# A change to a kernel

A Trainium2 kernel in raw Bass. Each change is traced through the code before it is run; then its result is given, and at the end why.

## The inputs

From the reference program:

~~~python
kernel_name = 'mk_decoder_preln_d1_seqx_r8_b2b85b'
~~~

The reference program's inputs, by name, type and shape:

~~~text
x: float32 [32, 56, 256]
ctx_2048: float32 [32, 1500, 256]
mask_BxS2_ik0: int32 [32, 1500]
L0_attn_W_kvd: float32 [256, 64]
L0_attn_b_kvd: float32 [64]
L0_attn_W_ku: float32 [64, 2048]
L0_attn_b_ku: float32 [2048]
L0_attn_W_vu: float32 [64, 2048]
L0_attn_b_vu: float32 [2048]
L0_attn_W_kr: float32 [64, 1024]
L0_attn_b_kr: float32 [1024]
L0_attn_W_qd: float32 [256, 192]
L0_attn_b_qd: float32 [192]
L0_attn_W_qu: float32 [192, 2048]
L0_attn_b_qu: float32 [2048]
L0_attn_W_qr: float32 [192, 1024]
L0_attn_b_qr: float32 [1024]
L0_attn_W_o: float32 [2048, 256]
L0_attn_b_o: float32 [256]
L0_xattn_Wq: float32 [256, 256]
L0_xattn_bq: float32 [256]
L0_xattn_Wk: float32 [256, 256]
L0_xattn_bk: float32 [256]
L0_xattn_Wv: float32 [256, 256]
L0_xattn_bv: float32 [256]
L0_xattn_Wo: float32 [256, 256]
L0_xattn_bo: float32 [256]
L0_xattn_ln_gamma: float32 [256]
L0_xattn_ln_beta: float32 [256]
L0_xattn_residual_scale: float32 []
L0_ffn_w_gating: float32 [2, 256, 1024]
L0_ffn_w_linear: float32 [1024, 256]
~~~

## The kernel

This version passes the check below. Parts that the changes do not touch are left out, as marked.

~~~python
from contextlib import ExitStack
import numpy as np
import concourse.bass as bass
from concourse import mybir
F32 = mybir.dt.float32
F32R = mybir.dt.float32r
BF16 = mybir.dt.bfloat16
FP8 = mybir.dt.float8e4
I32 = mybir.dt.int32
ACT = mybir.ActivationFunctionType
ALU = mybir.AluOpType
AX_X = mybir.AxisListType.X
P = 128
B, S, H = 32, 56, 256
KT = H // P
PAIRS = B // 2
T = 2 * S
SUP = 4
PPS = PAIRS // SUP
N = PPS * T
NH = 16
HD, RD, KVC, QC = 128, 64, 64, 192
HR = RD // 2
A_SCALE = 1.0 / float(np.sqrt(HD + RD))
QUADS = NH // 4
PPR = 2
ROUNDS = PAIRS // PPR
NR = PPR * T
UNITS = PPR * QUADS
# ... lines 30 to 32 left out
TILES = CL // TK
CHUNKS = 3
CK = CL // CHUNKS
# ... lines 36 to 46 left out
def build(nc, d, out):
    with ExitStack() as ctx:
        banks = ctx.enter_context(nc.psum_tensor("banks", [P, 8, 512], F32))
        bank = [banks[:, i, :] for i in range(8)]
        X = ctx.enter_context(nc.sbuf_tensor("X", [T, PAIRS, H], F32))
# ... lines 52 to 58 left out
    def sb(name, shape, dt=F32):
        return stack.enter_context(nc.sbuf_tensor(f"{tag}_{name}", shape, dt))
    def sem(name):
        return stack.enter_context(nc.semaphore(f"{tag}_{name}"))
# ... lines 63 to 70 left out
def norm_vector(nc, dve, n, rows):
# ... lines 72 to 76 left out
    dve.wait_ge(n["aggregated"], PAIRS)
    nc.vector.tensor_scalar(n["var"][:, :], n["mv"][:, :, 1], EPS, None, ALU.add).then_inc(n["var_ready"], 1)
    dve.wait_ge(n["sd_ready"], 1)
    nc.vector.reciprocal(n["rstd"][:, :], n["sd"][:, :]).then_inc(n["rstd_ready"], 1)
# ... lines 81 to 87 left out
def transpose_rows(nc, pe, XN, ident, bank, xn_ready, bank_read, turned):
    n = 0
    for s in range(SUP):
        pe.wait_ge(xn_ready, PPS * (s + 1))
        for kt in range(KT):
# ... lines 93 to 97 left out
            mm.then_inc(turned, 1)
            n += 1
def transpose_copies(nc, act, XT, bank, bank_read, turned):
    for n in range(SUP * KT):
        s, kt = n // KT, n % KT
        act.wait_ge(turned, n + 1)
        nc.scalar.activation(XT[:, kt, s * N:(s + 1) * N], bank[n % 4][:, 0:N], ACT.Copy).then_inc(bank_read, 1)
def latent_attention(nc, d, mem):
    bank, X, DL, ident, banks = mem
    with ExitStack() as stack:
        sb, sem = tools(nc, stack, "la")
        WD = sb("WD", [P, KT, H])
        bD = sb("bD", [P, 2])
        Aq = [[sb(f"Aq{i}{part}", [P, NH, P], F32R) for i in range(2)] for part in ("high", "low")]
        U = [sb(f"U{i}", [P, NH]) for i in range(2)]
        BQ = sb("BQ", [P, NH])
        CC = sb("CC", [T, NH])
        WKR = [sb(f"WKR{part}", [P, NH * RD], F32R) for part in ("high", "low")]
        AqS = [[sb(f"AqS{i}{part}", [P, NH * RD], F32R) for i in range(2)] for part in ("high", "low")]
        WKS = [sb(f"WKS{part}", [P, NH * RD], F32R) for part in ("high", "low")]
        BKR = sb("BKR", [P, NH // 2])
        BQS = sb("BQS", [P, NH // 2])
        BKS = sb("BKS", [P, NH // 2])
        WVO = sb("WVO", [P, NH // 2, H])
        OB = sb("OB", [T, H])
        COS = sb("COS", [P, S])
        SIN = sb("SIN", [P, S])
        MASK = sb("MASK", [T, T])
        XT = sb("XT", [P, KT, B * S])
# ... lines 127 to 129 left out
def fold_weights(nc, d, mem, la):
    bank, X, DL, ident, banks = mem
    XT, WD, bD, Aq, AqS, U, BQ, CC, WKR, WKS, BKR, BQS, BKS, WVO, OB, COS, SIN, MASK = la
    ATTN_LOADS = 16
    with ExitStack() as stack:
        sb, sem = tools(nc, stack, "fw")
# ... lines 136 to 154 left out
        xn_ready, turned, bank_read = sem("xn_ready"), sem("turned"), sem("bank_read")
# ... lines 156 to 158 left out
        with nc.Block() as block:
            @block.sync
            def _(sp):
# ... lines 162 to 172 left out
                sp.dma_start(bD[:, :], d["b_d"]).then_inc(attn_in, 16)
# ... lines 174 to 177 left out
                sp.dma_start(BKR[:, :], d["b_kr"]).then_inc(attn_in, 16)
                sp.dma_start(COS[:, :], d["cos"]).then_inc(attn_in, 16)
                sp.dma_start(SIN[:, :], d["sin"]).then_inc(attn_in, 16)
                sp.dma_start(MASK[:, :], d["mask_add"]).then_inc(attn_in, 16)
# ... lines 182 to 187 left out
                sp.dma_start(KRW[P - KVC:P, :], d["W_kr"]).then_inc(attn_in, 16)
                sp.wait_ge(attn_in, 16 * ATTN_LOADS)
            @block.gpsimd
            def _(pool):
# ... lines 192 to 196 left out
                nc.gpsimd.tensor_tensor(PROD[:, :], BQU[:, :], KUA[:, :, KVC], ALU.mult).then_inc(prod_ready, 1)
                nc.gpsimd.tensor_copy(BVB[:, :, :], BVU[:, :].unsqueeze(2).to_broadcast([P, NH, T])).then_inc(bvb_ready, 1)
                for i, (high, low, whole) in enumerate(((Aq[0][0], Aq[1][0], AW[0]), (Aq[0][1], Aq[1][1], AW[1]))):
                    pool.wait_ge(high_ready, i + 1)
                    nc.gpsimd.tensor_tensor(low[:, :, :], whole[:, :, :], high[:, :, :], ALU.subtract).then_inc(low_ready, 1)
                pool.wait_ge(high_ready, 3)
                nc.gpsimd.tensor_tensor(WKR[1][:, :], KRW[:, :], WKR[0][:, :], ALU.subtract).then_inc(low_ready, 1)
            @block.vector
            def _(dve):
# ... lines 206 to 210 left out
                for j in range(QUADS):
                    for i, rows in enumerate((P, QC - P)):
# ... lines 213 to 216 left out
                        nc.vector.tensor_copy(U[i][0:rows, 4 * j:4 * j + 4].rearrange("p (a b) -> p a b", b=2), a[:, :, :, KVC]).then_inc(qa_read, 1)
# ... lines 218 to 225 left out
                nc.vector.tensor_copy(CC[:, :], bank[6][0:T, 0:NH]).then_inc(small_read, 1)
                dve.wait_ge(small_done, 3)
                nc.vector.tensor_tensor(OB[:, :], bank[7][0:T, 0:H], BO[:, :], ALU.add).then_inc(small_read, 1)
            @block.scalar
            def _(act):
                norm_scalar(nc, act, n1)
                transpose_copies(nc, act, XT, bank, bank_read, turned)
                act.wait_ge(qa_read, 2 * QUADS)
                act.wait_ge(attn_in, 16 * ATTN_LOADS)
                for i in range(2):
                    nc.scalar.activation(Aq[0][i][:, :, :], AW[i][:, :, :], ACT.Copy).then_inc(high_ready, 1)
                nc.scalar.activation(WKR[0][:, :], KRW[:, :], ACT.Copy).then_inc(high_ready, 1)
                for part in range(2):
# ... lines 239 to 241 left out
                    for half in range(2):
                        other = slice((1 - half) * HR, (2 - half) * HR)
                        for i in range(2):
                            dst = AqS[part][i][:, :].rearrange("p (k b a r) -> p k b a r", b=2, a=2, r=HR)
                            for b in range(2):
                                cols = slice(b * RD + other.start, b * RD + other.stop)
                                nc.scalar.activation(dst[:, :, b, half, :], Aq[part][i][:, b::2, cols], ACT.Copy)
                        w = [t[part][:, :].rearrange("p (h a r) -> p h a r", a=2, r=HR) for t in (WKS, WKR)]
                        mm = nc.scalar.activation(w[0][:, :, half, :], w[1][:, :, 1 - half, :], ACT.Copy)
                mm.then_inc(swapped_ready, 1)
                for i in range(NH // 4):
                    act.wait_ge(vo_done, i + 1)
                    nc.scalar.activation(WVO[:, 2 * i:2 * i + 2, :],
                                         bank[i % 4][:, 0:2 * H].rearrange("p (a n) -> p a n", a=2), ACT.Copy).then_inc(vo_read, 1)
            @block.tensor
            def _(pe):
                pe.wait_ge(fold_in, 16 * 7)
                for j in range(QUADS):
                    for i, rows in enumerate((slice(0, P), slice(P, QC))):
                        if j:
                            pe.wait_ge(qa_read, 2 * j - 1 + i)
                        for q in range(4):
                            h = 4 * j + q
                            mm = nc.tensor.matmul(bank[4 + i][0:rows.stop - rows.start, q * (KVC + 1):(q + 1) * (KVC + 1)],
                                                  QUT[:, h, rows], KUA[:, h, :], start=True, stop=True)
                        mm.then_inc(qa_done, 1)
                for h in range(NH):
                    lo = (1 - h % 2) * RD
                    mm = nc.tensor.matmul(bank[6][lo:lo + KVC, h // 2:h // 2 + 1], KUA[:, h, 0:KVC], BQU[:, h:h + 1],
# ... lines 271 to 281 left out
                transpose_rows(nc, pe, XN, ident, bank, xn_ready, bank_read, turned)
                pe.wait_ge(bank_read, SUP * KT)
                for i in range(NH // 4):
                    for a in range(2):
                        for half in range(2):
                            h = 4 * i + 2 * a + half
                            mm = nc.tensor.matmul(bank[i % 4][half * KVC:(half + 1) * KVC, a * H:(a + 1) * H],
                                                  VUT[:, h, :], WO[:, h, :], start=True, stop=True)
                    mm.then_inc(vo_done, 1)
def latent_loop(nc, mem, la):
    bank, X, DL, ident, banks = mem
    XT, WD, bD, Aq, AqS, U, BQ, CC, WKR, WKS, BKR, BQS, BKS, WVO, OB, COS, SIN, MASK = la
    S_BANK, T_BANK, Z_BANK, O_BANK = 4, 5, 6, 7
    PER_SLOT = 5
    C_TILES, TURNED, CONSTS = 0, 2 + PER_SLOT, 3 + PER_SLOT
    TILES_ = 4 + PER_SLOT * UNITS
    READS = TILES_ - 2
    assert TILES_ % 4 == 0
    def place(k, kind):
        return 2 + PER_SLOT * k + kind + (2 if k else 0)
    query_at = {place(k, q): 2 * k + q for k in range(UNITS) for q in range(2)}
    with ExitStack() as stack:
        sb, sem = tools(nc, stack, "ll")
        C = [sb(f"C{i}", [P, NR]) for i in range(2)]
        CP = [[sb(f"C{i}{part}", [P, NR], F32R) for i in range(2)] for part in ("high", "low")]
        Q = [sb(f"Q{i}", [P, NH, NR]) for i in range(2)]
        K = [sb(f"K{i}", [P, NH, NR]) for i in range(2)]
        QR = [sb(f"QR{i}", [P, NR]) for i in range(2)]
# ... lines 310 to 316 stand in the diff
        PE_ = [sb(f"PE{i}", [T, 4, T]) for i in range(2)]
        SUM = [sb(f"SUM{i}", [T, 4]) for i in range(2)]
        RI = [sb(f"RI{i}", [T, 4]) for i in range(2)]
        PN = [sb(f"PN{i}", [T, 4, T]) for i in range(2)]
        PT = [sb(f"PT{i}", [T, 4, T]) for i in range(2)]
        ZZ = [sb(f"ZZ{i}", [P, NH // 2, T]) for i in range(2)]
        TO = [sb(f"TO{i}", [T, H]) for i in range(2)]
# ... lines 324 to 330 stand in the diff
            body(0, 0, True, False, False)
            body(1, 1, True, True, False)
            with eng.Fori(1, ROUNDS // 2) as i:
                body(i * 2, 0, True, True, True)
                body(i * 2 + 1, 1, True, True, True)
            body(ROUNDS, 0, False, True, True)
        def rope_rows(h):
            return slice(0, RD) if h % 2 == 0 else slice(RD, P)
        def latent_rows(h):
            return slice(RD, P) if h % 2 == 0 else slice(0, RD)
        def by_seq(table, rows):
            return table[rows, :].unsqueeze(1).to_broadcast([rows.stop - rows.start, NR // S, S])
        def seqs(ap):
            return ap.rearrange("p (b s) -> p b s", s=S)
        def heads(ap):
            return ap.rearrange("p (h t) -> p h t", h=4)
        with nc.Block() as block:
            @block.tensor
            def _(pe):
                def split_products(dst, stationary, moving, tiles):
                    for n, i in enumerate(tiles):
                        for a, c in ((0, 0), (0, 1), (1, 0)):
                            mm = nc.tensor.matmul(dst, stationary(a, i), moving(c, i), start=(n == 0 and a == c),
                                                  stop=(n == len(tiles) - 1 and a == 1))
                    return mm
                def await_bank(r, tile, first):
                    old, at = (r, tile - 4) if tile >= 4 else (r - 1, tile - 4 + TILES_)
# ... lines 358 to 364 stand in the diff
                        pe.wait_ge(abs_ready, old * NH + query_at[at] + 1)
                def project_latents(r, par, first):
                    for m in range(2):
                        await_bank(r, C_TILES + m, first)
                        for kt in range(KT):
                            mm = nc.tensor.matmul(bank[m][:, 0:NR], WD[:, kt, m * P:(m + 1) * P],
                                                  XT[:, kt, bass.ds(r * NR, NR)], start=(kt == 0), stop=(kt == KT - 1))
                        mm.then_inc(c_done, 1)
                def token_rows(r, par, first):
                    await_bank(r, TURNED, first)
                    for p in range(PPR):
                        mm = nc.tensor.transpose(bank[TURNED % 4][0:T, p * P:(p + 1) * P], C[1][:, p * T:(p + 1) * T], ident[:, :])
                    mm.then_inc(tile_done, 1)
                    await_bank(r, CONSTS, first)
                    for p in range(PPR):
                        for i in range(2):
                            mm = nc.tensor.matmul(bank[CONSTS % 4][0:T, p * NH:(p + 1) * NH], C[i][:, p * T:(p + 1) * T],
                                                  U[i][:, :], start=(i == 0), stop=(i == 1))
                    mm.then_inc(tile_done, 1)
                def tile(r, k, kind, first):
                    at = place(k, kind)
                    await_bank(r, at, first)
                    dst = bank[at % 4]
                    def latents(c, i):
                        return CP[c][i][:, :]
                    if kind < 2:
                        mm = split_products(dst[:, 0:NR], lambda a, i: Aq[a][i][:, 2 * k + kind, :], latents, (0, 1))
                    elif kind == 2:
                        mm = split_products(dst[:, 0:NR], lambda a, i: AqS[a][i][:, k * P:(k + 1) * P], latents, (0, 1))
                    else:
                        w = WKR if kind == 3 else WKS
                        mm = split_products(dst[:, 0:NR], lambda a, i: w[a][:, k * P:(k + 1) * P], latents, (1,))
                    mm.then_inc(tile_done, 1)
                def scores(par, u, k):
                    p, j = k // QUADS, k % QUADS
                    for q in range(4):
                        h = 4 * j + q
                        mm = nc.tensor.matmul(bank[S_BANK][0:T, q * T:(q + 1) * T], Q[1 - par][:, h, p * T:(p + 1) * T],
                                              K[1 - par][:, h, p * T:(p + 1) * T], start=True, stop=True)
                    mm.then_inc(s_done, 1)
                def transposes(u, k):
                    pe.wait_ge(pn_ready, u + 1)
                    for q in range(4):
                        mm = nc.tensor.transpose(bank[T_BANK][0:T, q * T:(q + 1) * T], PN[k % 2][:, q, :], ident[0:T, 0:T])
                    mm.then_inc(t_done, 1)
                def values(par, u, k):
                    pe.wait_ge(pt_ready, u + 1)
                    for half in range(2):
# ... lines 413 to 419 stand in the diff
                                              start=(m == 0), stop=(m == NH // 2 - 1))
                    mm.then_inc(o_done, 1)
                def round_(r, par, project, attend, older):
                    first = not attend
                    if project:
                        project_latents(r, par, first)
# ... lines 426 to 432 stand in the diff
                        if attend:
                            if before:
# ... lines 435 to 465 stand in the diff
                        pe.wait_ge(pt_ready, u)
                        transposes(u, UNITS - 1)
# ... lines 468 to 474 stand in the diff
                def probabilities(u, k):
                    act.wait_ge(nmax_ready, u + 1)
                    for q in range(4):
                        ex = nc.scalar.activation(PE_[k % 2][:, q, :], SC[k % 2][:, q, :], ACT.Exp,
                                                  bias=NM[k % 2][:, q:q + 1], scale=A_SCALE, accum_out=SUM[k % 2][:, q:q + 1])
                    ex.then_inc(exp_done, 1)
                def turned(u, k):
                    act.wait_ge(t_done, u + 1)
                    nc.scalar.activation(PT[k % 2][:, :, :], heads(bank[T_BANK][0:T, 0:4 * T]), ACT.Copy).then_inc(pt_ready, 1)
                def latent_half(r, par, k, q):
                    h = 2 * k + q
                    rows = latent_rows(h)
                    at = place(k, q)
                    act.wait_ge(tile_done, r * READS + at - 1)
# ... lines 489 to 517 stand in the diff
                        turned(u, UNITS - 1)
                rounds(act, round_)
            @block.vector
            def _(dve):
                def cosines(r, k, kind, dst, rows, bias):
                    at = place(k, kind)
                    dve.wait_ge(tile_done, r * READS + at - 1)
                    return nc.vector.scalar_tensor_tensor(out=seqs(dst), in0=seqs(bank[at % 4][rows, 0:NR]), scalar=bias[rows, :],
                                                          in1=by_seq(COS, rows), op0=ALU.add, op1=ALU.mult)
                def sines(r, k, kind, dst, bias):
                    at = place(k, kind)
# ... lines 529 to 543 stand in the diff
                    nc.vector.tensor_copy(ZZ[p][:, 2 * j:2 * j + 2, :], bank[Z_BANK][:, 0:2 * T].rearrange("p (a t) -> p a t", a=2)).then_inc(z_ready, 1)
                def residual(pair, p):
                    dve.wait_ge(o_done, pair + 1)
                    nc.vector.tensor_tensor(TO[p][:, :], bank[O_BANK][0:T, 0:H], OB[:, :], ALU.add).then_inc(o_read, 1)
                    dve.wait_ge(o_read, pair + 1)
# ... lines 549 to 597 stand in the diff
                        if q:
                            pool.wait_ge(rope_ready, before + 1)
                        rows = rope_rows(h)
# ... lines 601 to 633 stand in the diff
    with ExitStack() as stack:
        sb, sem = tools(nc, stack, "xa")
        WO = sb("WO", [P, KT, H])
        WK, WV = ([sb(f"{w}{part}", [P, KT, H], F32R) for part in ("high", "low")] for w in ("WK", "WV"))
        bq, bk, bv = (sb(b, [P, KT]) for b in ("bq", "bk", "bv"))
        BO = sb("BO", [T, H])
        RS = sb("RS", [T, 1])
        QT = [sb(f"QT{part}", [P, KT, B * S], F32R) for part in ("high", "low")]
        D8 = sb("D8", [P, HPT])
        D4 = sb("D4", [P, 4])
        SCL = sb("SCL", [TK, B * TILES])
        BIA = sb("BIA", [TK, B * TILES])
        xa = (WK, WV, WO, bk, bv, BO, RS, QT, D8, D4, SCL, BIA)
        cross_queries(nc, d, mem, xa, bq)
        cross_loop(nc, d, mem, xa)
def cross_queries(nc, d, mem, xa, bq):
    bank, X, DL, ident, banks = mem
    WK, WV, WO, bk, bv, BO, RS, QT, D8, D4, SCL, BIA = xa
    with ExitStack() as stack:
        sb, sem = tools(nc, stack, "xq")
        XN = sb("XN", [T, PAIRS, H])
        XT = sb("XT", [P, KT, B * S])
# ... lines 656 to 663 left out
        xn_ready, turned, bank_read = sem("xn_ready"), sem("turned"), sem("bank_read")
        q_done, q_high, q_read = sem("q_done"), sem("q_high"), sem("q_read")
        mask_step, rs_step, high_ready, low_ready = sem("mask_step"), sem("rs_step"), sem("high_ready"), sem("low_ready")
        with nc.Block() as block:
            @block.sync
            def _(sp):
# ... lines 670 to 673 left out
                sp.dma_start(MI[:, :], d["mask"]).then_inc(mask_in, 16)
                sp.wait_ge(w_in, 16 * 11)
            @block.vector
            def _(dve):
                norm_vector(nc, dve, n2, X)
                for g in range(PAIRS):
# ... lines 680 to 683 left out
                nc.vector.tensor_scalar(BO[:, :], BO0[:, :], RS[:, 0:1], None, ALU.mult).then_inc(rs_step, 1)
                for n in range(SUP * KT):
                    s, m = n // KT, n % KT
                    at = slice(s * N, (s + 1) * N)
                    dve.wait_ge(q_high, n + 1)
                    nc.vector.scalar_tensor_tensor(out=QT[1][:, m, at], in0=bank[4 + n % 4][:, 0:N], scalar=bq[:, m:m + 1],
                                                   in1=QT[0][:, m, at], op0=ALU.add, op1=ALU.subtract).then_inc(q_read, 1)
            @block.gpsimd
            def _(pool):
# ... lines 693 to 697 left out
                nc.gpsimd.tensor_scalar(SCL[:, :], AT[:, :], 1.0 / float(np.sqrt(XD)), None, ALU.mult).then_inc(mask_step, 1)
                nc.gpsimd.tensor_scalar(BIA[:, :], AT[:, :], CLIP, -CLIP, ALU.mult, ALU.add).then_inc(mask_step, 1)
                for i, (parts, whole) in enumerate(((WK, WK0), (WV, WV0))):
                    pool.wait_ge(high_ready, i + 1)
                    nc.gpsimd.tensor_tensor(parts[1][:, :, :], whole[:, :, :], parts[0][:, :, :], ALU.subtract).then_inc(low_ready, 1)
            @block.scalar
            def _(act):
                act.wait_ge(w_in, 16 * 11)
                for parts, whole in ((WK, WK0), (WV, WV0)):
                    nc.scalar.activation(parts[0][:, :, :], whole[:, :, :], ACT.Copy).then_inc(high_ready, 1)
                norm_scalar(nc, act, n2)
                transpose_copies(nc, act, XT, bank, bank_read, turned)
                for n in range(SUP * KT):
                    s, m = n // KT, n % KT
                    act.wait_ge(q_done, n + 1)
                    nc.scalar.activation(QT[0][:, m, s * N:(s + 1) * N], bank[4 + n % 4][:, 0:N], ACT.Identity,
                                         bias=bq[:, m:m + 1]).then_inc(q_high, 1)
# ... lines 715 to 727 left out
def cross_loop(nc, d, mem, xa):
    bank, X, DL, ident, banks = mem
    WK, WV, WO, bk, bv, BO, RS, QT, D8, D4, SCL, BIA = xa
    KV_BANK, O_BANK, D_BANK = (4, 5), 6, 7
# ... lines 732 to 734 left out
    with ExitStack() as stack:
        sb, sem = tools(nc, stack, "xl")
# ... lines 737 to 758 left out
        s_done, exp_done, clipped, summed = sem("s_done"), sem("exp_done"), sem("clipped"), sem("summed")
        pv_done, den_done, o_read, d_read, post = (sem(s) for s in ("pv_done", "den_done", "o_read", "d_read", "post"))
# ... lines 761 to 772 left out
        with nc.Block() as block:
            @block.sync
            def _(sp):
                def load(b):
                    return sp.dma_start(CTX[:, :, :], d["ctxT"][bass.ds(b, 1), :, :].rearrange("b (k p) n -> p (b k) n", p=P))
                def pair(g, first, last):
# ... lines 779 to 786 left out
            def _(pool):
                nc.gpsimd.memset(ONES[:, :], 1.0).then_inc(ones_ready, 1)
                def pair(g, first, last):
                    for j in range(2):
                        b = g * 2 + j
                        if not first:
                            pool.wait_ge(s_done, g * 2 * TILES - 2 * TILES + (j + 1) * TILES)
                            pool.wait_ge(exp_done, g * 2 * TILES - 2 * TILES + (j + 1) * TILES)
# ... lines 795 to 800 left out
                        at = bass.ds(g * 2 * TILES + j * TILES, TILES)
                        nc.gpsimd.tensor_copy(SCB[j][:, :], SCL[:, at])
                        nc.gpsimd.tensor_copy(BIB[j][:, :], BIA[:, at]).then_inc(mb_ready, 1)
                pairs(pool, pair)
            @block.tensor
            def _(pe):
# ... lines 807 to 826 left out
                def project(g):
# ... lines 828 to 837 left out
                def pair(g, first, last):
                    for j in range(2):
# ... lines 840 to 842 left out
                        before = not (first and j == 0)
# ... lines 844 to 859 left out
                        for t in range(TILES):
# ... lines 861 to 865 left out
                            if t >= 2 or before:
                                pe.wait_ge(exp_done, n - 1)
# ... lines 868 to 874 left out
                            mm.then_inc(s_done, 1)
                            if t >= LAG:
                                if t == LAG and before:
                                    pe.wait_ge(o_read, b)
# ... lines 879 to 888 left out
            def _(act):
                def high_piece(b, j, i):
                    return nc.scalar.activation(piece(CH[j], i), piece(CTX, i), ACT.Copy).then_inc(ctx_high, 1)
                def pair(g, first, last):
                    for j in range(2):
                        b = g * 2 + j
                        for i in range(KS):
                            c, m = i // KT, i % KT
                            act.wait_ge(k_done, b * KS + i + 1)
                            nc.scalar.activation(KH[:, m, c * CK:(c + 1) * CK], bank[KV_BANK[m]][:, 0:CK], ACT.Identity,
                                                 bias=bk[:, m:m + 1]).then_inc(kh_ready, 1)
                        act.wait_ge(mb_ready, b + 1)
                        for t in range(TILES):
                            n = g * 2 * TILES + j * TILES + t
                            act.wait_ge(v_done, n + 1)
                            nc.scalar.activation(V[t % PR][:, :], bank[KV_BANK[t % 2]][0:TK, 0:H], ACT.Copy).then_inc(v_ready, 1)
                            act.wait_ge(s_done, n + 1)
# ... lines 906 to 912 left out
                            nc.scalar.activation(PB[t % PR][:, :, :], banks[0:TK, sb0:sb0 + KT, 0:QW], ACT.Exp,
                                                 scale=SCB[j][:, t:t + 1], bias=BIB[j][:, t:t + 1]).then_inc(exp_done, 1)
# ... lines 915 to 924 left out
            def _(dve):
                def clip_and_sum(b, j, n, t):
                    dve.wait_ge(exp_done, n + 1)
                    pt = PB[t % PR][:, :, :]
                    nc.vector.tensor_scalar(pt, pt, E_HI, E_LO, ALU.min, ALU.max).then_inc(clipped, 1)
                    if t >= 1:
# ... lines 931 to 934 left out
                        nc.vector.tensor_tensor(ACC[j][:, :, :], prev[:, :, :], pt, ALU.add).then_inc(summed, 1)
                diag4 = D4[:, :].unsqueeze(2).to_broadcast([P, 4, S])
                def read_output(b):
# ... lines 938 to 941 left out
                    mm.then_inc(o_read, 1)
                def normalize_output(b, j):
# ... lines 944 to 947 left out
                    dve.wait_ge(o_read, b + 1)
                    nc.vector.tensor_reduce(OR[:, :, :], OM[:, :, :, :].rearrange("p k h s -> p k s h"), AX_X, ALU.add).then_inc(post, 1)
                    dve.wait_ge(d_read, b + 1)
                    nc.vector.tensor_reduce(DR[:, :, :], DM[:, :, :, :].rearrange("p k h s -> p k s h"), AX_X, ALU.add).then_inc(post, 1)
                    dve.wait_ge(post, b * POST + 2)
                    nc.vector.scalar_tensor_tensor(out=DE[:, :, :], in0=DR[:, :, :], scalar=1e-8, in1=DR[:, :, :],
                                                   op0=ALU.mult, op1=ALU.add).then_inc(post, 1)
                    dve.wait_ge(post, b * POST + 3)
                    nc.vector.reciprocal(RD_[:, :, :], DE[:, :, :]).then_inc(post, 1)
                    dve.wait_ge(post, b * POST + 4)
                    nc.vector.tensor_tensor(CR[:, :, :], OR[:, :, :], RD_[:, :, :], ALU.mult).then_inc(post, 1)
                    dve.wait_ge(post, b * POST + 5)
                    nc.vector.tensor_tensor(CN[:, :, j * S:(j + 1) * S], CR[:, :, :], bv[:, :].unsqueeze(2).to_broadcast([P, KT, S]),
                                            ALU.add).then_inc(cn_ready, 1)
                    nc.vector.tensor_scalar(RD_[:, 0, 0:1], CR[:, 0, 0:1], 0.0, None, ALU.mult).then_inc(post, 1)
                def read_delta(g):
                    dve.wait_ge(delta_done, g + 1)
                    nc.vector.scalar_tensor_tensor(out=DL[:, bass.ds(g, 1), :], in0=bank[D_BANK][0:T, 0:H].unsqueeze(1),
                                                   scalar=RS[:, 0:1], in1=BO[:, :].unsqueeze(1),
                                                   op0=ALU.mult, op1=ALU.add).then_inc(delta_ready, 1)
                def low_piece(b, j, i):
                    dve.wait_ge(ctx_high, b * KS + i + 1)
                    nc.vector.tensor_tensor(piece(CW[j], i), piece(CTX, i), piece(CH[j], i), ALU.subtract).then_inc(ctx_low, 1)
                def pair(g, first, last):
                    for j in range(2):
                        b = g * 2 + j
                        n0 = g * 2 * TILES + j * TILES
                        before = not (first and j == 0)
                        for i in range(KS):
# ... lines 977 to 981 left out
                            at = slice(c * CK, (c + 1) * CK)
                            nc.vector.scalar_tensor_tensor(out=KW[:, m, at], in0=bank[KV_BANK[m]][:, 0:CK], scalar=bk[:, m:m + 1],
                                                           in1=KH[:, m, at], op0=ALU.add, op1=ALU.subtract).then_inc(k_ready, 1)
# ... lines 985 to 1002 left out
def feed_forward(nc, d, mem, out):
    bank, X, DL, ident, banks = mem
    with ExitStack() as stack:
        sb, sem = tools(nc, stack, "ff")
# ... lines 1007 to 1012 left out
        with ExitStack() as inner:
# ... lines 1014 to 1022 left out
            turned, bank_read, id_ready = semi("turned"), semi("bank_read"), semi("id_ready")
            wq_half, wq_step = semi("wq_half"), semi("wq_step")
            with nc.Block() as block:
# ... lines 1026 to 1034 left out
                def _(act):
                    act.wait_ge(w_in, 64)
                    nc.scalar.activation(IDB[:, :], ident[:, :], ACT.Copy).then_inc(id_ready, 1)
                    norm_scalar(nc, act, nd)
                    norm_scalar(nc, act, n3)
                    for i, (src, _dst, n) in enumerate(parts):
                        if i:
                            act.wait_ge(wq_step, 4)
                        nc.scalar.activation(HF[:, 0:n], src[:, 0:n], ACT.Copy, scale=0.5, saturate=False).then_inc(wq_half, 1)
                    for n in range(SUP * KT):
                        s, kt = n // KT, n % KT
                        act.wait_ge(turned, n + 1)
# ... lines 1047 to 1079 left out
                def _(pe):
                    pe.wait_ge(id_ready, 1)
                    n = 0
                    for s in range(SUP):
                        pe.wait_ge(xq_ready, PPS * (s + 1))
                        for kt in range(KT):
                            if n >= 4:
                                pe.wait_ge(bank_read, n - 3)
                            dst = bank[n % 4][:, 0:N // 2].bitcast(BF16)
# ... lines 1089 to 1207 left out
def kernel(**inputs):
# ... lines 1209 to 1213 left out
    def heads(w):
        return w.T.reshape(NH, HD, -1).transpose(1, 0, 2)
# ... lines 1216 to 1242 left out
~~~

## The check

Each version is built for the chip and then run in the instruction-level simulator with its race detector on. The run must end, and the outputs must be finite and agree with the reference within bounds. A version can fail by a data race, a semaphore race, a deadlock, NaN or inf, wrong values, a read of memory that it has not written, or a refusal by the build. The simulator fills memory that was never written with NaN and refuses most reads of bytes that still belong to an earlier tile. The race detector takes semaphore waits and drains, with what follows from them, as order. Queue order serves between TensorE's matmuls and transposes, except in the row-tile case below; on another engine it does not order a compute instruction's write after an earlier compute instruction's read, whatever the distance. It also counts as data races, when nothing orders them, two engines on one PSUM bank and 32-partition quadrant, reads included; two matmuls from different row tiles of one tiling mode into one bank and quadrant; and two Pool instructions in which different Q7 cores both read or both write the same 16 partitions, the cores being counted from each operand's start partition. A wait on an engine's compute instruction covers its earlier compute instructions. Most reads of SBUF or PSUM bytes last written under another tensor's name are refused, padding included.

## Change 1, to the kernel above

~~~diff
--- before.py
+++ after.py
@@ -310,7 +310,8 @@
         KR = [sb(f"KR{i}", [P, NR]) for i in range(2)]
         KV = [sb(f"KV{i}", [T, PPR, KVC]) for i in range(2)]
         CQ = [sb(f"CQ{i}", [T, PPR, NH]) for i in range(2)]
-        CM = [sb(f"CM{i}", [T, 4, T]) for i in range(2)]
+        CQS = [sb(f"CQS{i}", [T, PPR, NH]) for i in range(2)]
+        MC = [sb(f"MC{i}", [T, 4]) for i in range(2)]
         SC = [sb(f"SC{i}", [T, 4, T]) for i in range(2)]
         MX = [sb(f"MX{i}", [T, 4]) for i in range(2)]
         NM = [sb(f"NM{i}", [T, 4]) for i in range(2)]
@@ -324,7 +325,7 @@
         c_done, c_read, c_low = sem("c_done"), sem("c_read"), sem("c_low")
         tile_done, tile_read = sem("tile_done"), sem("tile_read")
         abs_ready, kabs_ready, rope_ready = sem("abs_ready"), sem("kabs_ready"), sem("rope_ready")
-        cm_ready, s_done, s_masked, max_ready, nmax_ready = (sem(s) for s in ("cm_ready", "s_done", "s_masked", "max_ready", "nmax_ready"))
+        cqs_ready, mc_ready, s_done, s_masked, max_ready, nmax_ready = (sem(s) for s in ("cqs_ready", "mc_ready", "s_done", "s_masked", "max_ready", "nmax_ready"))
         exp_done, rsum_ready, pn_ready, t_done, pt_ready = (sem(s) for s in ("exp_done", "rsum_ready", "pn_ready", "t_done", "pt_ready"))
         z_done, z_ready, o_done, o_read, x_added = (sem(s) for s in ("z_done", "z_ready", "o_done", "o_read", "x_added"))
         def rounds(eng, body):
@@ -358,7 +359,8 @@
                     if first and tile < 4:
                         return
                     if at < 2:
-                        pe.wait_ge(c_read, old * 4 + 2 * at + 2)
+                        pe.wait_ge(c_read, old * 4 + at + 3)
+                        pe.wait_ge(c_low, old * 2 + at + 1)
                         return
                     pe.wait_ge(tile_read, old * READS + at - 1)
                     if at in query_at:
@@ -413,7 +415,7 @@
                         mm = nc.tensor.matmul(bank[Z_BANK][half * KVC:(half + 1) * KVC, 0:2 * T],
                                               KV[par][:, k // QUADS, :], PT[k % 2][:, half::2, :], start=True, stop=True)
                     mm.then_inc(z_done, 1)
-                def output(pair, u, p):
+                def output(u, p):
                     pe.wait_ge(z_ready, u + 1)
                     for m in range(NH // 2):
                         mm = nc.tensor.matmul(bank[O_BANK][0:T, 0:H], ZZ[p][:, m, :], WVO[:, m, :],
@@ -426,7 +428,7 @@
                     if attend:
                         pe.wait_ge(rope_ready, r * 2 * NH)
                         pe.wait_ge(abs_ready, r * NH)
-                        pe.wait_ge(kabs_ready, r * 2)
+                        pe.wait_ge(kabs_ready, r * 4)
                     for k in range(UNITS):
                         u = (r - 1) * UNITS + k
                         before = attend and (k >= 1 or older)
@@ -435,31 +437,30 @@
                                 pe.wait_ge(s_masked, u)
                             scores(par, u, k)
                         if k == 0 and project:
-                            pe.wait_ge(c_read, r * 4 + 4)
+                            pe.wait_ge(c_read, r * 4 + 2)
                             pe.wait_ge(c_low, r * 2 + 2)
                         if k == 1 and project:
+                            pe.wait_ge(c_read, r * 4 + 4)
                             token_rows(r, par, first)
-                        if attend and (k >= 2 or older) and (k - 2) % QUADS == QUADS - 1:
-                            p = ((k - 2) // QUADS) % 2
-                            pair = (r - 1) * PPR + (k - 2) // QUADS
-                            if older:
-                                pe.wait_ge(o_read, pair)
-                            output(pair, u - 2, p)
                         if project:
                             tile(r, k, 0, first)
+                            tile(r, k, 1, first)
                         if before:
                             if k >= 2 or older:
                                 pe.wait_ge(pt_ready, u - 1)
                             transposes(u - 1, k - 1)
+                        if attend and (k >= 2 or older) and (k - 2) % QUADS == QUADS - 1:
+                            if older:
+                                pe.wait_ge(o_read, (r - 1) * PPR + (k - 2) // QUADS)
+                            output(u - 2, ((k - 2) // QUADS) % 2)
                         if project:
-                            tile(r, k, 1, first)
                             tile(r, k, 2, first)
+                            tile(r, k, 3, first)
                         if before:
                             if k >= 2 or older:
                                 pe.wait_ge(z_ready, u - 1)
                             values((1 - par) if k >= 1 else par, u - 1, (k - 1) % UNITS)
                         if project:
-                            tile(r, k, 3, first)
                             tile(r, k, 4, first)
                     if not project:
                         u = ROUNDS * UNITS - 1
@@ -468,7 +469,7 @@
                         pe.wait_ge(z_ready, u)
                         values(1 - par, u, UNITS - 1)
                         pe.wait_ge(o_read, PAIRS - 1)
-                        output(PAIRS - 1, u, (PAIRS - 1) % 2)
+                        output(u, (PAIRS - 1) % 2)
                 rounds(pe, round_)
             @block.scalar
             def _(act):
@@ -489,29 +490,31 @@
                     nc.scalar.activation(Q[par][rows, h, :], bank[at % 4][rows, 0:NR], ACT.Identity, bias=BQ[rows, h:h + 1]).then_inc(abs_ready, 1)
                 def round_(r, par, project, attend, older):
                     if project:
-                        for m in range(2):
-                            act.wait_ge(c_done, r * 2 + m + 1)
-                            for dst in (C[m], CP[0][m]):
-                                nc.scalar.activation(dst[:, :], bank[m][:, 0:NR], ACT.Identity, bias=bD[:, m:m + 1]).then_inc(c_read, 1)
+                        for n, dst in enumerate((CP[0], C)):
+                            for m in range(2):
+                                if n == 0:
+                                    act.wait_ge(c_done, r * 2 + m + 1)
+                                else:
+                                    act.wait_ge(c_low, r * 2 + m + 1)
+                                nc.scalar.activation(dst[m][:, :], bank[m][:, 0:NR], ACT.Identity, bias=bD[:, m:m + 1]).then_inc(c_read, 1)
                     for k in range(UNITS):
                         u = (r - 1) * UNITS + k
+                        if project:
+                            if k % 2 == 0:
+                                act.wait_ge(c_read, r * 4 + 4)
+                                b, a = (k // 2) % 2, k // 4
+                                nc.scalar.activation(K[par][latent_rows(b), 8 * a + b:8 * a + 8:2, :],
+                                                     C[1][P - KVC:P, :].unsqueeze(1).to_broadcast([KVC, 4, NR]), ACT.Copy).then_inc(kabs_ready, 1)
+                            latent_half(r, par, k, 0)
+                            latent_half(r, par, k, 1)
+                        if attend and (k >= 1 or older):
+                            if k >= 3 or older:
+                                act.wait_ge(z_done, u - 2)
+                            turned(u - 1, k - 1)
                         if attend:
                             if k >= 2 or older:
                                 act.wait_ge(pn_ready, u - 1)
                             probabilities(u, k)
-                        if project:
-                            if k == 0:
-                                act.wait_ge(c_read, r * 4 + 4)
-                                kv = C[1][P - KVC:P, :].unsqueeze(1).to_broadcast([KVC, NH // 2, NR])
-                                for b in range(2):
-                                    nc.scalar.activation(K[par][latent_rows(b), b::2, :], kv, ACT.Copy).then_inc(kabs_ready, 1)
-                            latent_half(r, par, k, 0)
-                        if attend and (k >= 1 or older):
-                            if k >= 3 or older:
-                                act.wait_ge(z_done, u - 2)
-                            turned(u - 1, k - 1)
-                        if project:
-                            latent_half(r, par, k, 1)
                     if not project:
                         u = ROUNDS * UNITS - 1
                         act.wait_ge(z_done, u - 1)
@@ -529,15 +532,25 @@
                     dve.wait_ge(tile_done, r * READS + at - 1)
                     nc.vector.scalar_tensor_tensor(out=seqs(dst), in0=seqs(bank[at % 4][:, 0:NR]), scalar=bias[:, k:k + 1],
                                                    in1=by_seq(SIN, slice(0, P)), op0=ALU.add, op1=ALU.mult).then_inc(tile_read, 1)
-                def mask_and_max(u, k):
-                    i = k % 2
+                def mask(u, k):
                     dve.wait_ge(s_done, u + 1)
-                    dve.wait_ge(cm_ready, u + 1)
-                    nc.vector.tensor_tensor(SC[i][:, :, :], heads(bank[S_BANK][0:T, 0:4 * T]), CM[i][:, :, :], ALU.add).then_inc(s_masked, 1)
+                    nc.vector.tensor_tensor(SC[k % 2][:, :, :], heads(bank[S_BANK][0:T, 0:4 * T]),
+                                            MASK[:, :].unsqueeze(1).to_broadcast([T, 4, T]), ALU.add).then_inc(s_masked, 1)
+                def maximum(u, k):
                     dve.wait_ge(s_masked, u + 1)
-                    nc.vector.tensor_reduce(MX[i][:, :], SC[i][:, :, :], AX_X, ALU.max).then_inc(max_ready, 1)
+                    nc.vector.tensor_reduce(MX[k % 2][:, :], SC[k % 2][:, :, :], AX_X, ALU.max).then_inc(max_ready, 1)
+                def full_maximum(par, u, k):
+                    p, j = k // QUADS, k % QUADS
                     dve.wait_ge(max_ready, u + 1)
-                    nc.vector.tensor_scalar(NM[i][:, :], MX[i][:, :], -A_SCALE, None, ALU.mult).then_inc(nmax_ready, 1)
+                    nc.vector.tensor_tensor(MC[k % 2][:, :], MX[k % 2][:, :], CQ[1 - par][:, p, 4 * j:4 * j + 4], ALU.add).then_inc(mc_ready, 1)
+                def exp_offset(par, u, k):
+                    p, j = k // QUADS, k % QUADS
+                    dve.wait_ge(mc_ready, u + 1)
+                    nc.vector.scalar_tensor_tensor(out=NM[k % 2][:, :], in0=MC[k % 2][:, :], scalar=-A_SCALE,
+                                                   in1=CQS[1 - par][:, p, 4 * j:4 * j + 4], op0=ALU.mult, op1=ALU.add).then_inc(nmax_ready, 1)
+                def reciprocals(u, k):
+                    dve.wait_ge(exp_done, u + 1)
+                    nc.vector.reciprocal(RI[k % 2][:, :], SUM[k % 2][:, :]).then_inc(rsum_ready, 1)
                 def take_values(u, k):
                     p, j = (k // QUADS) % 2, k % QUADS
                     dve.wait_ge(z_done, u + 1)
@@ -549,49 +562,66 @@
                     xg = X[:, bass.ds(pair, 1), :]
                     nc.vector.tensor_tensor(xg, xg, TO[p][:, :].unsqueeze(1), ALU.add).then_inc(x_added, 1)
                 def round_(r, par, project, attend, older):
+                    if project:
+                        for m in range(2):
+                            dve.wait_ge(c_read, r * 4 + m + 1)
+                            nc.vector.scalar_tensor_tensor(out=CP[1][m][:, :], in0=bank[m][:, 0:NR], scalar=bD[:, m:m + 1],
+                                                           in1=CP[0][m][:, :], op0=ALU.add, op1=ALU.subtract).then_inc(c_low, 1)
                     for k in range(UNITS):
                         u = (r - 1) * UNITS + k
+                        before = attend and (k >= 1 or older)
+                        if before:
+                            reciprocals(u - 1, k - 1)
                         if attend:
-                            if k >= 2 or older:
-                                dve.wait_ge(exp_done, u - 1)
-                            mask_and_max(u, k)
+                            mask(u, k)
+                        if project and k == 1:
+                            dve.wait_ge(tile_done, r * READS + TURNED - 1)
+                            nc.vector.tensor_copy(KV[par][:, :, :], bank[TURNED % 4][0:T, 0:PPR * P].rearrange("t (p c) -> t p c", p=PPR)[:, :, P - KVC:P]).then_inc(tile_read, 1)
+                            dve.wait_ge(tile_done, r * READS + CONSTS - 1)
+                            nc.vector.tensor_tensor(CQ[par][:, :, :], bank[CONSTS % 4][0:T, 0:PPR * NH].rearrange("t (p h) -> t p h", p=PPR),
+                                                    CC[:, :].unsqueeze(1).to_broadcast([T, PPR, NH]), ALU.add).then_inc(tile_read, 1)
+                        h = 2 * k
+                        if project:
+                            cosines(r, k, 0, Q[par][rope_rows(h), h, :], rope_rows(h), BQ[:, h:h + 1]).then_inc(tile_read, 1)
+                        if attend:
+                            maximum(u, k)
                         if project:
                             if k == 1:
-                                dve.wait_ge(tile_done, r * READS + TURNED - 1)
-                                nc.vector.tensor_copy(KV[par][:, :, :], bank[TURNED % 4][0:T, 0:PPR * P].rearrange("t (p c) -> t p c", p=PPR)[:, :, P - KVC:P]).then_inc(tile_read, 1)
-                                dve.wait_ge(tile_done, r * READS + CONSTS - 1)
-                                nc.vector.tensor_tensor(CQ[par][:, :, :], bank[CONSTS % 4][0:T, 0:PPR * NH].rearrange("t (p h) -> t p h", p=PPR),
-                                                        CC[:, :].unsqueeze(1).to_broadcast([T, PPR, NH]), ALU.add).then_inc(tile_read, 1)
-                            for q in range(2):
-                                h = 2 * k + q
-                                cosines(r, k, q, Q[par][rope_rows(h), h, :], rope_rows(h), BQ[:, h:h + 1]).then_inc(tile_read, 1)
+                                dve.wait_ge(tile_read, r * READS + CONSTS - 1)
+                                nc.vector.tensor_scalar(CQS[par][:, :, :], CQ[par][:, :, :], A_SCALE, None, ALU.mult).then_inc(cqs_ready, 1)
+                            cosines(r, k, 1, Q[par][rope_rows(h + 1), h + 1, :], rope_rows(h + 1), BQ[:, h + 1:h + 2]).then_inc(tile_read, 1)
+                        if attend:
+                            full_maximum(par, u, k)
+                        if project:
                             if k >= 2 or attend:
                                 dve.wait_ge(rope_ready, r * 2 * NH + 4 * (k - 1))
                             sines(r, k, 2, QR[k % 2][:, :], BQS)
                         if attend:
-                            dve.wait_ge(exp_done, u + 1)
-                            nc.vector.reciprocal(RI[k % 2][:, :], SUM[k % 2][:, :]).then_inc(rsum_ready, 1)
+                            if k == 0:
+                                dve.wait_ge(cqs_ready, r)
+                            exp_offset(par, u, k)
                         if attend and (k >= 2 or older) and (k - 2) % QUADS == QUADS - 1:
                             residual((r - 1) * PPR + (k - 2) // QUADS, ((k - 2) // QUADS) % 2)
                         if project:
                             for q in range(2):
-                                h = 2 * k + q
-                                mm = cosines(r, k, 3, K[par][rope_rows(h), h, :], rope_rows(h), BKR[:, k:k + 1])
+                                mm = cosines(r, k, 3, K[par][rope_rows(h + q), h + q, :], rope_rows(h + q), BKR[:, k:k + 1])
                             mm.then_inc(tile_read, 1)
+                        if before:
+                            take_values(u - 1, k - 1)
+                        if project:
                             sines(r, k, 4, KR[k % 2][:, :], BKS)
-                        if attend and (k >= 1 or older):
-                            take_values(u - 1, k - 1)
                     if not project:
                         u = ROUNDS * UNITS - 1
+                        reciprocals(u, UNITS - 1)
                         take_values(u, UNITS - 1)
                         residual(PAIRS - 1, (PAIRS - 1) % 2)
                 rounds(dve, round_)
             @block.gpsimd
             def _(pool):
-                def constants(par, u, k):
-                    p, j = k // QUADS, k % QUADS
-                    nc.gpsimd.tensor_tensor(CM[k % 2][:, :, :], CQ[1 - par][:, p, 4 * j:4 * j + 4].unsqueeze(2).to_broadcast([T, 4, T]),
-                                            MASK[:, :].unsqueeze(1).to_broadcast([T, 4, T]), ALU.add).then_inc(cm_ready, 1)
+                def probabilities(u, k):
+                    pool.wait_ge(rsum_ready, u + 1)
+                    nc.gpsimd.tensor_tensor(PN[k % 2][:, :, :], PE_[k % 2][:, :, :], RI[k % 2][:, :].unsqueeze(2).to_broadcast([T, 4, T]),
+                                            ALU.mult).then_inc(pn_ready, 1)
                 def add_sines(dst, k, src, before):
                     for q in range(2):
                         h = 2 * k + q
@@ -601,33 +631,20 @@
                         nc.gpsimd.tensor_tensor(dst[rows, h, :], dst[rows, h, :], src[k % 2][rows, :], ALU.add).then_inc(rope_ready, 1)
                     pool.wait_ge(rope_ready, before + 2)
                 def round_(r, par, project, attend, older):
-                    if attend:
-                        pool.wait_ge(tile_read, (r - 1) * READS + CONSTS - 1)
-                        if older:
-                            pool.wait_ge(s_masked, (r - 1) * UNITS - 1)
-                        constants(par, (r - 1) * UNITS, 0)
-                    if project:
-                        for m in range(2):
-                            pool.wait_ge(c_read, r * 4 + 2 * m + 2)
-                            nc.gpsimd.tensor_tensor(CP[1][m][:, :], C[m][:, :], CP[0][m][:, :], ALU.subtract).then_inc(c_low, 1)
                     for k in range(UNITS):
                         u = (r - 1) * UNITS + k
+                        if attend and (k >= 1 or older):
+                            if k >= 3 or older:
+                                pool.wait_ge(t_done, u - 2)
+                            probabilities(u - 1, k - 1)
                         if project:
                             pool.wait_ge(tile_read, r * READS + place(k, 2) - 1)
                             add_sines(Q[par], k, QR, r * 2 * NH + 4 * k)
-                        if attend:
-                            pool.wait_ge(rsum_ready, u + 1)
-                            if k >= 2 or older:
-                                pool.wait_ge(t_done, u - 1)
-                            nc.gpsimd.tensor_tensor(PN[k % 2][:, :, :], PE_[k % 2][:, :, :], RI[k % 2][:, :].unsqueeze(2).to_broadcast([T, 4, T]),
-                                                    ALU.mult).then_inc(pn_ready, 1)
-                            if k + 1 < UNITS:
-                                if k >= 1 or older:
-                                    pool.wait_ge(s_masked, u)
-                                constants(par, u + 1, k + 1)
-                        if project:
                             pool.wait_ge(tile_read, r * READS + place(k, 4) - 1)
                             add_sines(K[par], k, KR, r * 2 * NH + 4 * k + 2)
+                    if not project:
+                        pool.wait_ge(t_done, ROUNDS * UNITS - 2)
+                        probabilities(ROUNDS * UNITS - 1, UNITS - 1)
                 rounds(pool, round_)
 def cross_attention(nc, d, mem):
     bank, X, DL, ident, banks = mem
~~~

### Trace

1. Hunks in order.
- `CM` is replaced by `CQS` [T,PPR,NH] and `MC` [T,4]; `cm_ready` by `cqs_ready`, `mc_ready`.
- `await_bank` for `at < 2` waits `c_read >= old*4+at+3` and `c_low >= old*2+at+1`.
- `output` loses `pair`; the `kabs_ready` wait becomes `r*4`.
- PE round: tiles go 0,1 / 2,3 / 4; `output` follows `transposes`; the `c_read` wait is split.
- ACT: copies go CP[0][0], CP[0][1], C[0], C[1]; the K copy is in four pieces; `probabilities` is last in the unit.
- DVE: takes over `CP[1]`, reading banks 0 and 1; softmax split into `mask`, `maximum`, `full_maximum`, `exp_offset`, `reciprocals`; the wait `exp_done >= u-1` is removed.
- Pool: `constants` and the `CP[1]` block go with their waits; `PN` is made one unit later.

2. Constants. UNITS=8, ROUNDS=8, TILES_=44, READS=42, TURNED=7, CONSTS=8, NR=224. `place(0,·)`=2..6, `place(k,·)`=4+5k.. for k≥1, so `place(7,4)`=43. SBUF shrinks: CM took 2×1792 B per partition, CQS and MC take 2×128 + 2×16 B.

3. Banks 0 and 1 with two readers. The PSUM page of the Trainium skill counts read against read on one bank and quadrant as a collision. Round 0, bank m: ACT reads after `c_done >= m+1`, `c_read` becomes m+1; DVE waits `c_read >= m+1`, reads, raises `c_low`; ACT's second copy waits `c_low >= m+1`, giving `c_read` = m+3. PE reuses the bank at tile 4+m after `c_read >= at+3` and `c_low >= at+1`. The three readers form a chain. The new operand has one PSUM input, one SBUF input and an F32R output, the form of the `QT[1]` line, which DVE can execute.

4. C and CP across rounds. PE waits `c_read >= 4r+2`, `c_low >= 2r+2` before tiles, covering all four CP buffers, and `4r+4` before `token_rows`. Rewrites in round r+1 follow `c_done`, raised by a later matmul than every PE reader. ACT's own K copies read `C[1]`; `pe.wait_ge(kabs_ready, r * 4)` is met before round r's tiles but after `project_latents`. The rewrite of `C[1]` waits on `c_low`, hence on `c_read >= 4r+2`, increments from ACT instructions later than those K copies, so they are covered.

5. K pieces. k=0,2,4,6 give (b,a)=(0,0),(1,0),(0,1),(1,1): heads 0,2,4,6 / 1,3,5,7 / 8..14 / 9..15. Sixteen heads, four increments a round, matching `r*4`. Are `K[par]` readers finished? Round r-1's scores precede `c_done` of round r on PE, and ACT waits on it first.

6. Arithmetic. Old bias: −A·max(S+CQ+MASK), applied to S+CQ+MASK. New: `SC`=S+MASK, `MC`=MX+CQ, `NM`=−A·MC+A·CQ=−A·MX. CQ is constant along a row, so the exponent is the same up to rounding that normalisation removes. `MASK` is loaded in `fold_weights` and was read in this loop before.

7. CQ and CQS. `CQ` is the increment for tile 8, count `r*42+7` of `tile_read` (tiles 2..8), which equals `r*READS+CONSTS-1`; the `CQS` line waits for it. `exp_offset` waits `cqs_ready >= r` at k=0, which also covers `CQ[1-par]`; `full_maximum` at k=0 comes earlier, yet DVE already waited on that `tile_read` count in round r-1. Rewrites in round r+1 come after self-waits on `max_ready` of later DVE instructions. DVE's `tile_read` order stays 7, 8, then kinds 0..4, matching PE.

8. Removed wait `exp_done >= u-1`. `mask(u)` writes `SC[k%2]`, last read by exp(u-2). `reciprocals(u-1)` precedes it with `exp_done >= u`, which is stronger. With `before` false (u=0) no reader exists; at u=1 the buffer is fresh. `NM` is covered alike. `MX` and `MC` rewrites follow the self-wait `s_masked >= u+1`, later than their readers at u-2.

9. `RI`, `PE_`, `SUM`, `PN`. ACT's `pn_ready >= u-1` means PN(u-2) is done before exp(u) overwrites `PE_` and `SUM`; it implies `rsum_ready >= u-1`. `RI` for unit v is written after `exp_done >= v+1`, whose exp waited on PN(v-2). Pool's PN(u-1) waits `t_done >= u-2`, transposes(u-3), the reader of that slot. Tail: PN(63) waits `t_done >= 62`, transposes(61).

10. Can the queues cycle? Middle unit (r,k). PE: scores(u), tile0, tile1, transposes(u-1) needing PN(u-1). Pool makes PN(u-1) first in unit k, needing reciprocals(u-1), first in DVE's unit k, needing exp(u-1), last in ACT's unit k-1, needing `exp_offset(u-1)`. On DVE that follows `sines(k-1,2)`, needing tile2 of unit k-1, issued after transposes(u-2): all earlier. `rope_ready >= 32r+4(k-1)` needs Pool's unit k-2. ACT `turned(u-1)` needs transposes(u-1); exp(u) follows; values(u-1) needs `pt_ready >= u`, not exp(u). Tile2 awaits tile `at-4`, kind 3 of k-1; tile3 awaits kind 4 of k-1; tile4 awaits kind 0 of k and `latent_half(k,0)`. None points forward.

11. Round start. ACT's round r begins with `c_done`; PE's `project_latents` awaits tiles 40 and 41 of r-1 (kinds 1, 2 of k=7). DVE's `c_low` precedes reciprocals(u-1) and needs only ACT's first copies, which follow exp(u-1), whose inputs lie in round r-1. At k=1, `token_rows` awaits tile 3 and tile 4, read in DVE's unit 0; tile 9 awaits tile 5. DVE does `mask(u)` then KV, in PE's order. Progress holds.

12. Query banks. ACT reads `latent_rows`, DVE `rope_rows`: disjoint quadrants. `abs_ready` order remains h=2k, 2k+1.

13. `output` and `residual`. At (k-2)%4==3, k=1 or 5. `output(u-2)` waits `z_ready >= u-1`, `take_values(u-2)` in DVE's unit k-1. `residual` in DVE's unit k needs `o_done`, which follows transposes(u-1), dependent only on the head of that unit. `ZZ[p]` is rewritten four units on, after `z_done` from later matmuls. For r=2, k=1: pair 2−1=1, `o_read >= 1` covers pair 0's read of bank 7.

14. `KR[k%2]` written by `sines(k,4)`: the wait `rope_ready >= 32r+4(k-1)` covers Pool's reads at k-2. `KV[par]` written at k=1 of round r: its last reader is values at k=0 of round r on PE, before `token_rows`, whose `tile_done` DVE waits for. `PT`: `turned(u-1)` waits `z_done >= u-2`, values(u-3). Bank 5: transposes(u-1) waits `pt_ready >= u-1`. `CP[1]` rewrite follows `c_read`, hence `c_done`.

15. Tail round r=8: DVE runs reciprocals(55..62) in the loop, then 63; Pool PN(63); PE transposes(63) waits `pn_ready >= 64`. Counts meet. New waits each have a single incrementing engine, and every value is reached in order.

16. No cycle, unordered access or changed value was found. The riskiest new access is DVE's read of `bank[m]` between ACT's two reads, closed by `dve.wait_ge(c_read, r * 4 + m + 1)` and `act.wait_ge(c_low, r * 2 + m + 1)`. The version should pass.

Verdict before the run: it passes the check (chance of passing: 85 in 100).

### Result

The version passed the check.

## Why change 1 passed

A near version failed with a data race:

~~~text
PsumBankConflict: PSUM bank conflict (core 0): Activation READ(banks) and the earlier DVE READ(banks) both use PSUM bank 0, partitions 0-31, and nothing orders them: the earlier instruction is DVE instruction #81 and engine Activation is only synchronized with DVE instructions through #80.
[cut]
~~~

From that version to this one:

~~~diff
--- before.py
+++ after.py
@@ -495,4 +495,6 @@
                                 if n == 0:
                                     act.wait_ge(c_done, r * 2 + m + 1)
+                                else:
+                                    act.wait_ge(c_low, r * 2 + m + 1)
                                 nc.scalar.activation(dst[m][:, :], bank[m][:, 0:NR], ACT.Identity, bias=bD[:, m:m + 1]).then_inc(c_read, 1)
                     for k in range(UNITS):
~~~

The change moves the low part `CP[1]` from Pool, which subtracted SBUF buffers, to a DVE `scalar_tensor_tensor` with `in0=bank[m][:, 0:NR]`. In the original kernel ACT alone read the latent projection from `bank[m]`; now two engines read it over all 128 partitions. The deciding rule comes from the Trainium skill, page "PSUM — Partial Sum Buffer": two engines on one bank and 32-partition quadrant collide, read against read included. The message applies the same rule.

Two waits chain the three reads. `dve.wait_ge(c_read, r * 4 + m + 1)` puts DVE after ACT's copy into `CP[0][m]`. `act.wait_ge(c_low, r * 2 + m + 1)` puts ACT's copy into `C[m]` after DVE's read. PE's reuse of the bank waits on both `c_read` and `c_low`.

The near version lacks the `c_low` wait, so its `n == 1` copies have no wait of their own. Its message reports an Activation read and an earlier DVE read of bank 0, partitions 0-31, with Activation synchronized only through DVE #80. The pair is likely DVE's write of `CP[1][0]` (#81) and ACT's copy into `C[0]`; the message names only `banks`. By the skill page such an overlap gives an error status and mostly wrong data for the readers; on a chip this was not run.

The trace in hindsight. Step 3 decided it: it found the ACT, DVE, ACT chain on `bank[m]`, and step 16 named `act.wait_ge(c_low, r * 2 + m + 1)`, the line the near version lacks. The recount confirms `place(7,4)` = 43, tiles 40 and 41 before `project_latents`, the `tile_read` count `r*42+7` for tile 8, and the tail wait `t_done >= 62`. Step 3 argued the legality of the F32R output from PSUM by likeness to the `QT[1]` line; the build accepting it settles that. Step 6's clause on rounding is too strong: normalisation removes an error common to a row, such as that of `NM`, but the old kernel also rounded S+CQ+MASK element by element, and that difference does not cancel. The pass shows only that the outputs stay within the bounds for these inputs in the simulator.

To carry over. When a change gives a PSUM bank a second reading engine, list every read of that bank and quadrant and find a semaphore wait between each neighbouring pair on different engines. That includes the first engine's later read, which needs a wait on the new reader, its own or one that reaches it through another engine's waits.
